# A change to a kernel

A Trainium2 kernel in raw Bass. Each change is traced through the code before it is run; then its result is given, and at the end why.

## The inputs

From the reference program:

~~~python
kernel_name = 'mk_seq_preln_d1_jaxref_r4_102af7'
~~~

The reference program's inputs, by name, type and shape:

~~~text
L0_attn_x: float32 [8, 512, 256]
L0_attn_qkv_w: float32 [768, 256]
L0_attn_out_w: float32 [256, 256]
L0_ffn_w1_w: float32 [1024, 256]
L0_ffn_w1_s: float32 [1024]
L0_ffn_w2_w: float32 [1024, 256]
L0_ffn_w2_s: float32 [1024]
L0_ffn_h1_w: float32 [1024, 1024]
L0_ffn_h1_s: float32 [1024]
L0_ffn_h2_w: float32 [1024, 1024]
L0_ffn_h2_s: float32 [1024]
L0_ffn_w3_w: float32 [256, 1024]
L0_ffn_w3_s: float32 [256]
~~~

## The kernel

This version passes the check below. Parts that the changes do not touch are left out, as marked.

~~~python
import concourse.bass as bass
from concourse import mybir
from contextlib import ExitStack
F32 = mybir.dt.float32
F32R = mybir.dt.float32r
U16 = mybir.dt.uint16
I32 = mybir.dt.int32
ALU = mybir.AluOpType
ACT = mybir.ActivationFunctionType
AX = mybir.AxisListType
P = 128
NB, SEQ, EMB = 8, 512, 256
HEADS, HD = 16, 16
HID = 1024
NT = SEQ // P
NF = EMB // P
NH = HID // P
# ... lines 18 to 23 left out
UNITS = NT * HEADS // UH
# ... lines 25 to 29 left out
SM_RING = 3
STAT_RING = 4
# ... lines 32 to 39 stand in the diff
DEEP = 2 * NH
HALF = SEQ // 2
STEPS = UNITS + NT
SLOTS, SLOT = NH, HID
H1_AT, H2_AT, DN_AT, UP_AT = 0, NH, 2 * NH, 2 * NH + 2
CHUNKS = UP_AT + 4
DN_SLOTS, UP_SLOTS = (0, 1), (2, 3, 4, 5)
FIRST = {0: H1_AT, 1: H1_AT + 1, 2: UP_AT, 3: UP_AT + 1, 4: UP_AT + 2, 5: UP_AT + 3, 6: H1_AT + 6, 7: H1_AT + 7}
OTHERS = [n for n in range(CHUNKS) if n not in FIRST.values()]
CHECKS = (SLOTS + 6) // 2
# ... lines 50 to 61 left out
def layer_kernel(nc, x, qkvT, outT, ffn_w, ffn_s, s3row, rope, mask, small, out):
    x_v = x.rearrange("b (t p) e -> b p t e", p=P)
    out_v = out.rearrange("b (t p) e -> b t p e", p=P)
    qk_scratch = [[nc.dram_tensor(f"qk_scratch{c % 2}{f}", (2, PAIRS // NF, P, SEQ), F32, kind="Internal").ap()
                   for f in range(NF)] for c in range(2)]
    w_scratch = nc.dram_tensor("w_scratch", (P, CHUNKS * SLOT), F32, kind="Internal").ap()
    W_UP, W_H1 = 0, 2 * NF * HID
    W_H2 = W_H1 + NH * HID
    W_DN = W_H2 + NH * HID
    def chunk_of_weights(n):
        if n < DN_AT:
            layer, m = divmod(n, NH)
            at = (W_H1, W_H2)[layer]
            return ffn_w[:, at:at + NH * HID].rearrange("p (k o) -> p k o", o=HID)[:, :, m * P:(m + 1) * P]
        if n < UP_AT:
            at = W_DN + (n - DN_AT) * SLOT
            return ffn_w[:, at:at + SLOT].rearrange("p (k o) -> p k o", o=P)
        m = 2 * (n - UP_AT)
        return ffn_w[:, W_UP:W_H1].rearrange("p (u o) -> p u o", o=HID)[:, :, m * P:(m + 2) * P]
    ctx = ExitStack()
    with ctx:
        def sem(name):
            return ctx.enter_context(nc.semaphore(name))
# ... lines 85 to 88 left out
        def sb(name, shape, dt=F32, at=None):
            size = 4
            for n in shape[1:]:
                size *= n
            if at is None:
                at = used[0]
                used[0] = (at + size + 31) // 32 * 32
                assert used[0] <= base + arena_bytes, (name, used[0] - base, arena_bytes)
            return nc.alloc_sbuf_tensor_at(name, shape, dt, offset=at)
        W = sb("W", [P, SLOTS, SLOT], F32R)
        a_at = used[0]
        a_hi = sb("a_hi", [P, NH, SEQ], F32R)
        a_lo = sb("a_lo", [P, NH, SEQ], F32R)
        b_at = used[0]
        b_hi = sb("b_hi", [P, NH, SEQ], F32R)
        b_lo = sb("b_lo", [P, NH, SEQ], F32R)
        a_sum = sb("a_sum", [P, NH, SEQ], at=a_at)
        a_act = sb("a_act", [P, NH, SEQ], at=a_at + NH * SEQ * 4)
        b_sum = sb("b_sum", [P, NH, SEQ], at=b_at)
        b_act = sb("b_act", [P, NH, SEQ], at=b_at + NH * SEQ * 4)
        x2_hi = sb("x2_hi", [P, NF, SEQ], F32R, at=b_at)
        x2_lo = sb("x2_lo", [P, NF, SEQ], F32R, at=b_at + NF * SEQ * 4)
        silu = sb("silu", [P, 4, HALF], at=b_at + 2 * NF * SEQ * 4)
        stage_a = sb("stage_a", [P, SLOTS, SLOT], at=a_at)
        stage_b = sb("stage_b", [P, 6, SLOT], at=b_at + 2 * NF * SEQ * 4)
        Ks = sb("Ks", [P, PAIRS, SEQ], F32R)
# ... lines 115 to 119 left out
        x_in = sb("x_in", [P, NT, EMB])
        rot = sb("rot", [P, 2, SEQ], at=x_at)
        x1 = sb("x1", [P, NT, EMB])
# ... lines 123 to 129 stand in the diff
        k_at = used[0]
        k = sb("k", [P, NF, SEQ])
        xn2 = sb("xn2", [P, NT, EMB], at=k_at)
        v_even = sb("v_even", [P, NT, EMB])
        v_odd = sb("v_odd", [P, NT, EMB])
        split = sb("split", [P, 4, SEQ], F32R)
        split_first = sb("split_first", [P, 4, SEQ], F32R, at=pt_at)
        inv_sum = sb("inv_sum", [P, EMB])
        rinv_wide = sb("rinv_wide", [P, HEADS, HD])
        Vg = sb("Vg", [HEADS * NGLOB, EMB])
# ... lines 140 to 158 left out
        low_sum = sb("low_sum", [P, CHECKS + 1])
        low_all = sb("low_all", [P, 1])
        exact_int = sb("exact_int", [1, 1], I32)
        qkv_w = sb("qkv_w", [P, NF, 3 * EMB])
        out_w = sb("out_w", [P, NF, EMB])
        scales = sb("scales", [P, 4, NH])
        s3 = sb("s3", [P, EMB])
        cos_sin = sb("cos_sin", [P, 2, SEQ])
# ... lines 167 to 169 left out
        at = 0
        ident = consts[:, at:at + P]
        at += P
        headmask = consts[:, at:at + HPT]
        at += HPT
        minus_half = consts[:, at:at + 1]
        at += 1
        assert at + UH * NGLOB + 4 * UH == small.shape[1]
# ... lines 178 to 183 left out
        def v_bank(b, t):
            if b == 1:
                return bank[t // 2][:, t % 2 * EMB:(t % 2 + 1) * EMB]
            return bank[4 + t % 2][:, 0:EMB]
        def parts_of(b, f):
            return split_first if (b, f) == (0, 1) else split
        consts_loaded = sem("consts_loaded")
# ... lines 191 to 196 stand in the diff
        h1_staged = [sem(f"h1_staged{n}") for n in range(2)]
        up_staged = sem("up_staged")
        dn_staged = sem("dn_staged")
        h2_staged = [sem(f"h2_staged{n}") for n in range(NH // 2)]
        w_placed = sem("w_placed")
        late_seen = sem("late_seen")
# ... lines 203 to 206 left out
        split_saved = [[sem(f"split_saved{f}{kind}") for kind in "qk"] for f in range(NF)]
# ... lines 208 to 211 left out
        low_summed = sem("low_summed")
# ... lines 213 to 269 left out
        mul_done = sem("mul_done")
# ... lines 271 to 275 left out
        deep_split = sem("deep_split")
        down_done = sem("down_done")
# ... lines 278 to 284 stand in the diff
            return r + 2 < NB
        def tile_at(n, lag):
# ... lines 287 to 289 left out
        def _(sp):
            def save_split(b, f, kind):
                sp.wait_ge(split_done, 2 * NF * b + 2 * f + kind + 1)
                if b >= 2:
                    if kind:
# ... lines 295 to 304 stand in the diff
                used = UNITS * b + GROUPS * (t - 1) + GROUPS // NF * (f + 1)
                wait(sp, s_done, 2 * used)
                pairs = slice(f * PAIRS // NF, (f + 1) * PAIRS // NF)
                for half in range(2):
                    rows = slice(half * PARTS * HD, (half + 1) * PARTS * HD)
                    sp.dma_start(Qs[rows, pairs, half, :].bitcast(F32),
                                 qk_scratch[b % 2][f][0].rearrange("s p c -> p s c")[rows, :, t * P:(t + 1) * P])\
                        .then_inc(q_stacked[f], 16)
            def load_keys(b, f):
                sp.wait_ge(split_saved[f][1], 16 * SAVES * (b + 1))
                wait(sp, s_done, HALVES * b)
                sp.dma_start(Ks[:, f * PAIRS // NF:(f + 1) * PAIRS // NF, :].bitcast(F32),
                             qk_scratch[b % 2][f][1].rearrange("s p c -> p s c")).then_inc(k_stacked[f], 16)
            def load_first_stacks(b):
                for f in range(NF):
                    load_queries(b, 0, f)
                    load_keys(b, f)
            def save_weights(n):
                src = chunk_of_weights(n)
                sp.dma_start(w_scratch[:, n * SLOT:(n + 1) * SLOT].rearrange("p (k o) -> p k o", o=src.shape[2]), src)\
                    .then_inc(scratch_written[n], 16)
            def load_weights(n, slot):
                sp.wait_ge(scratch_written[n], 16)
                sp.dma_start(W[:, slot, :].bitcast(F32), w_scratch[:, n * SLOT:(n + 1) * SLOT])\
                    .then_inc(w_loaded[slot], 16)
            def load_x(b):
                wait(sp, rope_done, 2 * NF * b)
                sp.dma_start(x_in[:, :, :], x_v[b]).then_inc(x_loaded, 16)
            def load_x1(b):
                if b:
                    sp.wait_ge(y_copied, 16 * b)
                    sp.wait_ge(xn2_done, NT * b)
                sp.dma_start(x1[:, :, :], x_v[b]).then_inc(x1_loaded, 16)
            def store_y(b):
                for t in range(NT):
                    sp.wait_ge(y_done, NT * b + t + 1)
                    sp.dma_start(out_v[b, t], y_acc[:, t, :]).then_inc(y_stored, 16)
            def copy_x1(b):
                if b:
                    sp.wait_ge(y_stored, 16 * NT * b)
                else:
                    sp.wait_ge(low_summed, CHECKS + 1)
                sp.wait_ge(x1_added, NT * (b + 1))
                sp.dma_start(y_acc[:, :, :], x1[:, :, :]).then_inc(y_copied, 16)
            def beside_attention(r):
                deep = max(r, 0) * DEEP
                shift = 0 if r >= 0 else SHIFT
                for n in range(UNITS):
                    if has_a(r) and n % 2 and n < LATER:
                        load_queries(r + 1, n // GROUPS + 1, n % GROUPS // 2)
                    if r >= 0:
                        sp.wait_ge(deep_done, deep + n + 1)
                        if n < NH:
                            load_weights(H2_AT + n, n)
                        elif n - NH in DN_SLOTS:
                            load_weights(DN_AT + n - NH, n - NH)
                        elif r + 1 < NB:
                            if n - NH in UP_SLOTS:
                                load_weights(UP_AT + UP_SLOTS.index(n - NH), n - NH)
                            else:
                                load_weights(H1_AT + n - NH, n - NH)
                    if r == 0 and 4 <= n < 4 + SLOTS:
                        save_weights(FIRST[n - 4])
                    if r >= 0 and has_q(r):
                        if n in (4, 5, 6, 7):
                            save_split(r + 2, (n - 4) // 2, n % 2)
                        if n == 8 and r + 3 < NB:
                            load_x(r + 3)
# ... lines 373 to 378 stand in the diff
                            save_weights(OTHERS[2 * n - 28])
                            save_weights(OTHERS[2 * n - 27])
                if has_q(r):
                    load_first_stacks(r + 2)
            sp.dma_start(x_in[:, :, :], x_v[0]).then_inc(x_loaded, 16)
            sp.dma_start(consts[:, :], small).then_inc(consts_loaded, 16)
            sp.dma_start(qkv_w[:, :, :], qkvT).then_inc(qkv_loaded, 16)
            sp.dma_start(cos_sin[:, :, :], rope).then_inc(rope_loaded, 16)
# ... lines 387 to 403 stand in the diff
            for r in range(NB):
                if r:
                    sp.wait_ge(down_done, NT * r)
# ... lines 407 to 410 left out
                if r + 1 < NB:
                    load_x1(r + 1)
                sp.wait_ge(gated_done, GATED * (r + 1))
                for slot in UP_SLOTS:
                    load_weights(H1_AT + slot, slot)
                beside_attention(r)
            store_y(NB - 1)
            sp.wait_ge(y_stored, 16 * NT * NB)
        @block.tensor
        def _(pe):
# ... lines 421 to 449 left out
            def qk_projection(r, n):
                b, f, kind = r + 2, n // 2, n % 2
# ... lines 452 to 455 left out
                col = kind * EMB + f * P
# ... lines 457 to 470 left out
            def v_projection(r, tiles=range(NT)):
                b = r + 2
                for t in tiles:
# ... lines 474 to 476 left out
                    elif t < 2:
# ... lines 478 to 480 left out
                    for kk in range(NF):
                        mm = nc.tensor.matmul(v_bank(b, t), xnT[:, kk, t * P:(t + 1) * P],
                                              qkv_w[:, kk, 2 * EMB:3 * EMB], start=(kk == 0), stop=(kk == NF - 1))
                    mm.then_inc(v_done, 1)
            def values_of_first(r):
# ... lines 486 to 488 left out
                for kk in range(NF):
                    mm = nc.tensor.matmul(MISC[0:HEADS * NGLOB, 0:EMB],
                                          xnG[:, kk, :, :].rearrange("p h j -> p (h j)"),
                                          qkv_w[:, kk, 2 * EMB:3 * EMB], start=(kk == 0), stop=(kk == NF - 1))
                mm.then_inc(vg_done, 1)
            def scores(a, n):
# ... lines 495 to 499 left out
                if a == 0 and n == 0:
                    pe.wait_ge(q_zeroed, 2)
# ... lines 502 to 508 stand in the diff
                for half in range(2):
                    for c2 in range(2):
# ... lines 511 to 537 left out
            def weighted_values(a, n):
                i, g = n // GROUPS, n % GROUPS
                f = g * UH // HPT
                pe.wait_ge(cur_kept, UNITS * a + n + 1)
                if i:
                    pe.wait_ge(prev_kept, LATER * a + n - GROUPS + 1)
                if g == 0:
                    wait(pe, pv_kept, NT * a + i)
                out = bank[7][:, f * P:(f + 1) * P]
                v = (v_even, v_odd)[g % 2]
                for side in ((1, 0) if i else (1,)):
                    for c in range(UH):
                        col = f * P + 32 * c
                        mm = nc.tensor.matmul(out[32 * c:32 * c + 32, :], v[:, i - 1 + side, col:col + 32],
                                              PT[:, n % 2, side, c, :], start=(g == 0 and side == 1),
                                              stop=(g == GROUPS - 1 and side == (0 if i else 1) and i < 2),
                                              skip_group_check=True)
                if g == GROUPS - 1:
                    if i > 1:
                        pe.wait_ge(vg_kept, a + 1)
                        pe.wait_ge(glob_kept, 2 * a + i - 1)
                        for f in range(NF):
                            mm = nc.tensor.matmul(bank[7][:, f * P:(f + 1) * P], Vg[:, f * P:(f + 1) * P], PgT[:, :],
                                                  start=False, stop=(f == NF - 1), skip_group_check=True)
                    pe.wait_ge(rinv_spread, NT * a + i + 1)
                    for f in range(NF):
                        mm = nc.tensor.transpose(
                            bank[7][:, EMB + f * P:EMB + (f + 1) * P],
                            rinv_wide[:, f * HPT:(f + 1) * HPT, :].rearrange("p h d -> p (h d)"), ident)
                mm.then_inc(pv_done, 1)
            def out_projection(r, i):
# ... lines 569 to 574 stand in the diff
                mm.then_inc(o_done, 1)
            def ln2_transposes(r, i):
                a = r + 1
                misc_free(r, f"n{i}")
                pe.wait_ge(xn2_done, NT * a + i + 1)
                for f in range(NF):
                    mm = nc.tensor.transpose(MISC[:, f * P:(f + 1) * P], xn2[:, i, f * P:(f + 1) * P], ident)
                mm.then_inc(ln2_turned, 1)
            def gated_tile(r, s, general):
                half, m = s // NH, s % NH
                if s < 4:
                    if r:
                        pe.wait_ge(y_done, NT * (r - 1) + s + 1)
                    elif s == 0:
                        pe.wait_ge(s_free, HALVES)
                    elif s == 2:
                        pe.wait_ge(v_kept, 2 * NT * 2)
                else:
                    pe.wait_ge(mul_done, GATED * r + s - 3)
                if m == 0:
                    pe.wait_ge(x2lo_done, NT * r + NT // 2 * (half + 1))
                slot = UP_SLOTS[m // 2]
                if half == 0 and m % 2 == 0:
                    if r:
                        pe.wait_ge(w_loaded[slot], 16 * 3 * r)
                    elif m == 0:
                        pe.wait_ge(w_placed, SLOTS)
                cols = slice(half * HALF, (half + 1) * HALF)
                for u in range(2):
                    for kk in range(NF):
                        col = ((u * NF + kk) * 2 + m % 2) * P
                        lhsT = W[:, slot, col:col + P]
                        for part, h in enumerate((x2_hi, x2_lo)):
# ... lines 608 to 610 left out
                            mm = nc.tensor.matmul(bank[DOWN_BANKS[s % 4]][:, u * HALF:(u + 1) * HALF],
                                                  lhsT.bitcast(F32) if general else lhsT, rhs,
                                                  start=(kk == 0 and part == 0), stop=(kk == NF - 1 and part == 1))
                mm.then_inc(gated_done, 1)
            def deep_quarter(r, n, quarter, general):
# ... lines 616 to 624 stand in the diff
                    elif m in UP_SLOTS:
                        pe.wait_ge(w_loaded[m], 16 * (3 * r + 1 + layer))
                    else:
                        wait(pe, w_loaded[m], 16 * (2 * r + layer))
                for kk in (2 * quarter, 2 * quarter + 1):
                    if n == 0:
                        pe.wait_ge(up_split, GATED * r + NH + kk + 1)
# ... lines 632 to 634 left out
                    for part, h in enumerate((h_hi, h_lo)):
# ... lines 636 to 638 left out
                        mm = nc.tensor.matmul(bank[n % 2][:, :], lhsT.bitcast(F32) if general else lhsT, rhs,
                                              start=(kk == 0 and part == 0), stop=(kk == NH - 1 and part == 1))
                if quarter == 3:
                    mm.then_inc(deep_done, 1)
            def down_tile(r, t, general):
                if t < 2:
                    if has_a(r):
                        pe.wait_ge(s_free, HALVES * (r + 2))
                    else:
                        pe.wait_ge(mul_done, GATED * (r + 1))
# ... lines 649 to 653 left out
                for kk in range(NH):
                    if t == 0:
                        pe.wait_ge(deep_split, DEEP * r + NH + kk + 1)
                    rhs = W[:, kk // 4, kk % 4 * EMB:(kk % 4 + 1) * EMB]
                    for part, h in enumerate((a_hi, a_lo)):
# ... lines 659 to 661 left out
                        mm = nc.tensor.matmul(bank[DOWN_BANKS[t]][:, 0:EMB], lhsT,
                                              rhs.bitcast(F32) if general else rhs,
                                              start=(kk == 0 and part == 0), stop=(kk == NH - 1 and part == 1))
                mm.then_inc(down_done, 1)
# ... lines 666 to 672 stand in the diff
                    deep_quarter(r, n, 0, general)
                if with_a and 0 <= t < UNITS:
                    turn_cur(a, t)
                if with_f and n < DEEP:
# ... lines 677 to 690 stand in the diff
                    down_tile(r, n - DEEP, general)
                if with_q and nq in LN1_STEPS:
# ... lines 693 to 697 left out
                if with_a:
# ... lines 699 to 702 left out
                    if n in (UNITS + 1, UNITS + 2):
                        ln2_transposes(r, n - UNITS)
            def beside_attention(r, general, first=0):
                for n in range(first, STEPS):
                    step(r, n, general)
                    if r == -1 and n >= UNITS:
                        v_projection(r, [n - UNITS])
                if has_q(r):
                    if r >= 0:
                        v_projection(r)
                    values_of_first(r)
# ... lines 714 to 729 left out
            exact = pe.value_load(exact_int[0:1, 0:1], min_val=0, max_val=1)
            def rounds(general):
# ... lines 732 to 738 stand in the diff
            with pe.If(exact):
                rounds(False)
# ... lines 741 to 743 left out
        def _(act):
# ... lines 745 to 748 left out
            def split_hi(r, n):
                b, f, kind = r + 2, n // 2, n % 2
                act.wait_ge(rope_done, 2 * NF * b + n + 1)
                if (b, f) == (1, 0):
                    act.wait_ge(split_saved[0][kind], 16 * SAVES)
                elif b:
                    act.wait_ge(split_saved[1 - f][kind], 16 * SAVES * (b + f))
                nc.scalar.activation(parts_of(b, f)[:, 2 * kind, :], (q, k)[kind][:, f, :], ACT.Copy,
                                     scale=SPLIT_SCALE[kind]).then_inc(qkhi_done, 1)
            def keep_v(r):
# ... lines 759 to 763 left out
                for t in range(NT):
                    act.wait_ge(v_done, NT * b + (t | 1 if b == 1 else t) + 1)
                    for unit, v in enumerate((v_even, v_odd)):
# ... lines 767 to 791 left out
            def gelu(r, layer, part):
                m0, m1 = GELU_TILES[part]
# ... lines 794 to 797 left out
            def keep_x2hi(a, i):
                act.wait_ge(ln2_turned, NT * a + i + 1)
# ... lines 800 to 818 stand in the diff
                        act.wait_ge(h1_staged[n // 2], 16)
                    elif n == 4:
                        act.wait_ge(up_staged, 16)
                    elif n == 6:
                        act.wait_ge(dn_staged, 16)
                    words = stage_a[:, 2 * n:2 * n + 2, :] if n < SLOTS // 2 else stage_b[:, 2 * n - SLOTS:2 * n - SLOTS + 2, :]
                    words = words.rearrange("p s c -> p (s c)").bitcast(U16)
                    halves = words[:, 0:4 * SLOT:2]
                else:
                    act.wait_ge(late_seen, SLOTS - 1)
                    halves = seen[:, :].bitcast(U16)[:, 0:2 * SLOT:2]
                wait(act, low_summed, n)
                nc.scalar.activation(halves if n == CHECKS else junk[:, :], halves, ACT.Copy,
                                     accum_out=low_sum[:, n:n + 1]).then_inc(low_summed, 1)
            def gated(r):
                def up_hi(s):
                    half, m = s // NH, s % NH
                    cols = slice(half * HALF, (half + 1) * HALF)
                    act.wait_ge(mul_done, GATED * r + s + 1)
                    nc.scalar.copy(a_hi[:, m, cols], a_act[:, m, cols]).then_inc(uphi_done, 1)
                for s in range(GATED):
                    act.wait_ge(gated_done, GATED * r + s + 1)
                    if s >= 4:
                        act.wait_ge(mul_done, GATED * r + s - 3)
                    nc.scalar.activation(silu[:, s % 4, :], bank[DOWN_BANKS[s % 4]][:, 0:HALF], ACT.Silu,
# ... lines 844 to 850 stand in the diff
                a, with_a, with_q, with_f = r + 1, has_a(r), has_q(r), r >= 0
                for n in range(STEPS):
                    nq = n if r >= 0 else n - SHIFT
                    if r == -1:
                        stage_later(n)
                    if with_q and nq - 1 in LN1_STEPS:
                        keep_xnT(r, nq - 1 - LN1_STEPS[0])
                    if with_q and 0 <= nq - QK_STEP - 2 < 2 * NF:
                        split_hi(r, nq - QK_STEP - 2)
                    if with_f and n in (NH, 2 * NH):
                        gelu(r, n // NH - 1, 3)
                    if with_a:
                        if n == 14:
                            keep_globals(a, 0)
                        if n < UNITS:
                            exponentials(a, n)
                        if GROUPS <= n - T_LAG < UNITS:
                            keep_prev(a, n - T_LAG)
                        if n == UNITS:
                            keep_x2hi(a, 0)
                        if n == UNITS + 1:
                            keep_globals(a, 1)
                        if n in (UNITS + 2, UNITS + 3):
                            keep_x2hi(a, n - UNITS - 1)
                    if with_f and n % NH == 4 and n < 2 * NH:
                        gelu(r, n // NH, 0)
                    if with_f and n % NH == 6 and n < 2 * NH:
# ... lines 878 to 885 stand in the diff
                    keep_v(r)
            act.wait_ge(x_loaded, 16)
# ... lines 888 to 893 stand in the diff
            split_hi(-2, 1)
            check_weights(0)
            split_hi(-2, 2)
            check_weights(1)
            split_hi(-2, 3)
# ... lines 899 to 906 stand in the diff
        @block.vector
        def _(dve):
# ... lines 909 to 918 left out
            def rotary(b, n):
                dst = (q, k)[n % 2][:, n // 2, :]
# ... lines 921 to 923 left out
                nc.vector.tensor_tensor(dst, qk_bank(b, n)[:, :], cos_sin[:, 0, :], ALU.mult).then_inc(cos_done, 1)
                nc.vector.stream_shuffle(rot[:, n % 2, :], qk_bank(b, n)[:, :], [p ^ 1 for p in range(32)])\
                    .then_inc(rot_done, 1)
            def split_lo(b, n):
                f, kind = n // 2, n % 2
                dve.wait_ge(qkhi_done, 2 * NF * b + n + 1)
                nc.vector.scalar_tensor_tensor(parts_of(b, f)[:, 2 * kind + 1, :], (q, k)[kind][:, f, :],
                                               SPLIT_SCALE[kind], parts_of(b, f)[:, 2 * kind, :].bitcast(F32), ALU.mult, ALU.subtract)\
                    .then_inc(split_done, 1)
            def global_keys(b):
                dve.wait_ge(rope_done, 2 * NF * (b + 1))
                nc.vector.tensor_tensor(
                    Kg[:, :, :, :], k[:, :, 0:NGLOB].unsqueeze(2).broadcast_to([P, NF, HPT, NGLOB]),
                    headmask.unsqueeze(1).unsqueeze(3).broadcast_to([P, NF, HPT, NGLOB]), ALU.mult).then_inc(kg_done, 1)
# ... lines 938 to 949 left out
            def keep_vg(b):
# ... lines 951 to 953 left out
                nc.vector.tensor_tensor(
                    Vg[:, :].rearrange("p (h d) -> p h d", d=HD),
                    MISC[0:HEADS * NGLOB, 0:EMB].rearrange("p (h d) -> p h d", d=HD),
                    vg_mask[:, :].unsqueeze(2).broadcast_to([HEADS * NGLOB, HEADS, HD]), ALU.mult).then_inc(vg_kept, 1)
            def masked_min(a, n):
# ... lines 959 to 962 left out
                elif n >= SM_RING:
# ... lines 964 to 981 left out
            def keep_cur(a, n):
                dve.wait_ge(cur_turned, UNITS * a + n + 1)
                wait(dve, pv_done, UNITS * a + n - 1)
                if a == 0 and n == 0:
                    for kind in range(2):
                        dve.wait_ge(split_saved[1][kind], 16 * SAVES)
                nc.vector.tensor_copy(PT[:, n % 2, 1, :, :].rearrange("p c q -> p (c q)"), bank[5][:, :])\
                    .then_inc(cur_kept, 1)
            def keep_heads(a, i):
                dve.wait_ge(pv_done, UNITS * a + GROUPS * (i + 1))
                nc.vector.tensor_copy(inv_sum[:, :], bank[7][:, EMB:2 * EMB]).then_inc(inv_done, 1)
                dve.wait_ge(inv_done, NT * a + i + 1)
                nc.vector.tensor_tensor(featT[:, :, i * P:(i + 1) * P],
                                        bank[7][:, 0:EMB].rearrange("p (f q) -> p f q", f=NF),
                                        inv_sum[:, :].rearrange("p (f q) -> p f q", f=NF), ALU.mult)\
                    .then_inc(pv_kept, 1)
            def residual(a, i):
# ... lines 999 to 1001 left out
                nc.vector.tensor_tensor(x1[:, i, :], x1[:, i, :], MISC[:, 0:EMB], ALU.add).then_inc(x1_added, 1)
# ... lines 1003 to 1010 left out
            def keep_x2lo(a, i):
                dve.wait_ge(x2hi_done, NT * a + i + 1)
                nc.vector.tensor_tensor(
                    x2_lo[:, :, i * P:(i + 1) * P], MISC[:, 0:EMB].rearrange("p (f q) -> p f q", f=NF),
                    x2_hi[:, :, i * P:(i + 1) * P].bitcast(F32), ALU.subtract).then_inc(x2lo_done, 1)
            def keep_sum(r, n):
                layer, m = n // NH, n % NH
                dve.wait_ge(deep_done, DEEP * r + n + 1)
                nc.vector.tensor_scalar((b_sum, a_sum)[layer][:, m, :], bank[n % 2][:, :],
                                        scales[:, 2 + layer, m:m + 1], None, ALU.mult).then_inc(sum_kept, 1)
            def finish_y(r, t):
                ps = bank[DOWN_BANKS[t]][:, 0:EMB]
                dve.wait_ge(down_done, NT * r + t + 1)
                nc.vector.tensor_tensor(ps, ps, s3[:, :], ALU.mult).then_inc(down_scaled, 1)
                if t == 0:
                    dve.wait_ge(y_copied, 16 * (r + 1))
                dve.wait_ge(down_scaled, NT * r + t + 1)
# ... lines 1028 to 1041 stand in the diff
                nc.vector.tensor_reduce(low_all[:, :], low_sum[:, :], AX.X, ALU.max).then_inc(low_found, 1)
            def no_low_bits():
                dve.wait_ge(low_added, 1)
                nc.vector.tensor_scalar(exact_int[:, :], bank[0][0:1, 0:1], 0.0, None, ALU.is_ge).then_inc(low_ready, 1)
            def gated(r):
                for s in range(GATED):
                    half, m = s // NH, s % NH
                    if s == 2:
                        ln2_apply(r, NT - 1)
                    dve.wait_ge(silu_done, GATED * r + s + 1)
# ... lines 1052 to 1058 stand in the diff
                for n in range(STEPS):
                    nq = n if r >= 0 else n - SHIFT
# ... lines 1061 to 1068 left out
                    if with_a:
# ... lines 1070 to 1075 left out
                        if 0 <= n - T_LAG < UNITS:
                            keep_cur(a, n - T_LAG)
# ... lines 1078 to 1089 left out
                    if with_q:
# ... lines 1091 to 1097 left out
                            split_lo(b, nq - QK_STEP - 2)
                        if nq == GS_STEP:
# ... lines 1100 to 1107 stand in the diff
                    residual(a, NT - 1)
                if with_f:
# ... lines 1110 to 1125 left out
            split_lo(0, 2 * NF - 1)
            keep_global_scores(0)
# ... lines 1128 to 1135 stand in the diff
        @block.gpsimd
        def _(pool):
# ... lines 1138 to 1145 left out
            def spread_first(b):
                pool.wait_ge(xnT_done, NF * b + 1)
                wait(pool, vg_done, b)
                nc.gpsimd.tensor_copy(xnG[:, :, :, :], xnT[:, :, 0:NGLOB].unsqueeze(2).broadcast_to([P, NF, HEADS, NGLOB]))\
                    .then_inc(xg_done, 1)
            def rotary(b, n):
                dst = (q, k)[n % 2][:, n // 2, :]
# ... lines 1153 to 1157 left out
                nc.gpsimd.tensor_tensor(dst, dst, rot[:, n % 2, :], ALU.add).then_inc(rope_done, 1)
# ... lines 1159 to 1163 left out
            def spread_rinv(a, i):
                pool.wait_ge(rinv_done, NT * a + i + 1)
                wait(pool, pv_done, UNITS * a + GROUPS * i)
                nc.gpsimd.tensor_copy(rinv_wide[:, :, :], rinv[:, :].unsqueeze(2).broadcast_to([P, HEADS, HD]))\
                    .then_inc(rinv_spread, 1)
            def place_global(a, n):
# ... lines 1170 to 1174 left out
                elif a:
# ... lines 1176 to 1194 left out
            def place_weights(slot):
                if slot in UP_SLOTS:
                    pool.wait_ge(up_staged, 16)
                    j = UP_SLOTS.index(slot)
                    src = stage_b[:, 0:4, j * 2 * P:(j + 1) * 2 * P]
                else:
                    for n in range(2):
                        pool.wait_ge(h1_staged[n], 16)
                    src = stage_a[:, :, slot * P:(slot + 1) * P]
                nc.gpsimd.tensor_copy(W[:, slot, :].rearrange("p (k o) -> p k o", o=src.shape[2]), src).then_inc(w_placed, 1)
            def deep_lo(r, layer, part):
                hi, lo, full = ((b_hi, b_lo, b_act), (a_hi, a_lo, a_act))[layer]
                pool.wait_ge(gelu_done, 2 * len(GELU_TILES) * r + len(GELU_TILES) * layer + part + 1)
                for m in range(*GELU_TILES[part]):
                    nc.gpsimd.tensor_tensor(lo[:, m, :], full[:, m, :], hi[:, m, :].bitcast(F32), ALU.subtract)\
                        .then_inc(deep_split, 1)
            def gated(r):
                ln2(r, NT - 1)
                for s in range(GATED):
                    half, m = s // NH, s % NH
                    cols = slice(half * HALF, (half + 1) * HALF)
                    pool.wait_ge(uphi_done, GATED * r + s + 1)
                    nc.gpsimd.tensor_tensor(a_lo[:, m, cols], a_act[:, m, cols], a_hi[:, m, cols].bitcast(F32),
                                            ALU.subtract).then_inc(up_split, 1)
            def beside_attention(r):
# ... lines 1220 to 1227 stand in the diff
                    if with_a:
                        if 2 * GROUPS <= n + 1 < UNITS:
                            place_global(a, n + 1)
                        if (i := tile_at(n, 5)) is not None:
                            spread_rinv(a, i)
                        if n < UNITS + 1 and (i := tile_at(n, 8)) is not None:
                            ln2(a, i)
                            if r >= 0 and i < 2:
                                ln2_apply(a, i)
                        if r == -1 and n in (14, 15):
                            ln2_apply(a, n - 14)
                    if with_q and nq == 0:
                        ln1(b)
                    if with_q and nq == QK_STEP:
                        spread_first(b)
                    if with_q and 0 <= nq - QK_STEP - 1 < 2 * NF:
                        rotary(b, nq - QK_STEP - 1)
                    if with_f and n % NH == 5 and n < 2 * NH:
                        deep_lo(r, n // NH, 0)
                    if with_f and n % NH == 6 and n < 2 * NH:
                        deep_lo(r, n // NH, 1)
                    if with_a and 2 * GROUPS <= n - 1 < UNITS:
                        pack_global(a, n - 1)
                    if with_q and n == UNITS:
                        take_global_scores(b)
            for unit, v in enumerate((v_odd, v_even)):
# ... lines 1254 to 1256 left out
            for half in range(2):
                rows = slice((1 - half) * PARTS * HD, (2 - half) * PARTS * HD)
                wait(pool, q_zeroed, half)
                nc.gpsimd.memset(Qs[rows, :, half, :].bitcast(F32), 0.0).then_inc(q_zeroed, 1)
# ... lines 1261 to 1267 left out
            for slot in range(SLOTS):
                if slot not in UP_SLOTS:
                    place_weights(slot)
            take_global_scores(0)
            beside_attention(-1)
            for r in range(NB):
                gated(r)
                beside_attention(r)
def rope_tables(np):
    inv_freq = (np.float32(1.0) / np.float32(10000.0)
                ** (np.arange(0, HD, 2, dtype=np.float32) / np.float32(HD))).astype(np.float32)
    freqs = np.outer(np.arange(SEQ, dtype=np.float32), inv_freq).astype(np.float32)
# ... lines 1280 to 1284 left out
def masks(np):
    qi, kj = np.arange(P)[:, None], np.arange(P)[None, :]
    before, own = np.where(kj >= qi, 0.0, FAR_OFF), np.where(kj <= qi, 0.0, FAR_OFF)
    before_1 = np.where((kj >= qi) | (kj < NGLOB), 0.0, FAR_OFF)
    window = np.stack([np.concatenate([before, own], 1), np.concatenate([before_1, own], 1)], 1).astype(np.float32)
    rows = np.arange(P)
    headmask = np.where(rows[:, None] // HD == np.arange(HPT)[None, :], -SCALE, 0.0).astype(np.float32)
# ... lines 1292 to 1300 left out
def kernel(**inputs):
# ... lines 1302 to 1310 left out
    qkv = np.concatenate([qkv[:2 * EMB], qkv[2 * EMB:][order]], 0)
    ffn_w = np.concatenate([tiled(given[f"L0_ffn_{n}_w"].T).reshape(P, -1) for n in ("w1", "w2", "h1", "h2", "w3")], 1)
    ffn_s = np.stack([given[f"L0_ffn_{n}_s"].reshape(NH, P).T for n in ("w1", "w2", "h1", "h2")], 1)
    window, small = masks(np)
    arrays = {
        "x": given["L0_attn_x"], "qkvT": tiled(qkv.T), "outT": tiled(given["L0_attn_out_w"].T[order]),
        "ffn_w": ffn_w, "ffn_s": ffn_s, "s3row": given["L0_ffn_w3_s"].reshape(1, EMB),
# ... lines 1318 to 1321 left out
    for name, a in arrays.items():
        feed[f"in_{name}"] = np.ascontiguousarray(a)
        args.append(nc.dram_tensor(f"in_{name}", a.shape, mybir.dt.from_np(a.dtype), kind="ExternalInput").ap())
    args.append(nc.dram_tensor("y", (NB, SEQ, EMB), F32, kind="ExternalOutput").ap())
# ... lines 1326 to 1328 left out
~~~

## The check

Each version is built for the chip and then run in the instruction-level simulator with its race detector on. The run must end, and the outputs must be finite and agree with the reference within bounds. A version can fail by a data race, a semaphore race, a deadlock, NaN or inf, wrong values, a read of memory that it has not written, or a refusal by the build. The simulator fills memory that was never written with NaN and refuses most reads of bytes that still belong to an earlier tile. The race detector takes semaphore waits and drains, with what follows from them, as order. Queue order serves between TensorE's matmuls and transposes, except in the row-tile case below; on another engine it does not order a compute instruction's write after an earlier compute instruction's read, whatever the distance. It also counts as data races, when nothing orders them, two engines on one PSUM bank and 32-partition quadrant, reads included; two matmuls from different row tiles of one tiling mode into one bank and quadrant; and two Pool instructions in which different Q7 cores both read or both write the same 16 partitions, the cores being counted from each operand's start partition. A wait on an engine's compute instruction covers its earlier compute instructions. Most reads of SBUF or PSUM bytes last written under another tensor's name are refused, padding included.

## Change 1, to the kernel above

~~~diff
--- before.py
+++ after.py
@@ -32,8 +32,7 @@
 PARTS = 4
 PAIRS = HEADS // 2
 SPLIT_SCALE = (-SCALE, 1.0)
-Q_PARTS, K_PARTS = (0, 0, 1, 1), (2, 3, 2, 3)
-SAVES = PARTS
+SAVES = 2
 T_LAG, PV_LAG = 2, 3
 HALVES = 2 * UNITS
 GATED = 2 * NH
@@ -123,7 +122,7 @@
         y_at = used[0]
         y_acc = sb("y_acc", [P, NT, EMB])
         junk = sb("junk", [P, 2 * SLOT], U16, at=y_at)
-        seen = sb("seen", [P, SLOT], I32, at=y_at)
+        seen = sb("seen", [P, SLOT], I32, at=a_at)
         featT = sb("featT", [P, NF, SEQ])
         xnT = sb("xnT", [P, NF, SEQ])
         q = sb("q", [P, NF, SEQ])
@@ -191,6 +190,7 @@
         qkv_loaded = sem("qkv_loaded")
         rope_loaded = sem("rope_loaded")
         msk_loaded = sem("msk_loaded")
+        out_loaded = sem("out_loaded")
         attn_loaded = sem("attn_loaded")
         scratch_written = [sem(f"scratch_written{n}") for n in range(CHUNKS)]
         w_loaded = [sem(f"w_loaded{n}") for n in range(SLOTS)]
@@ -278,7 +278,7 @@
         down_scaled = sem("down_scaled")
         y_done = sem("y_done")
         block = ctx.enter_context(nc.Block())
-        N_CONST = 3
+        N_CONST = 2
         def has_a(r):
             return r + 1 < NB
         def has_q(r):
@@ -295,10 +295,11 @@
                         sp.wait_ge(k_stacked[f], 16 * (b - 1))
                     else:
                         sp.wait_ge(q_stacked[f], 32 * NT * (b - 1))
-                rows = qk_scratch[b % 2][f][kind].rearrange("s (e a d) c -> a s e d c", e=2, a=PARTS)
-                for part, source in enumerate((Q_PARTS, K_PARTS)[kind]):
-                    sp.dma_start(rows[part].rearrange("s e d c -> (s e) d c"),
-                                 parts_of(b, f)[:, source, :].bitcast(F32)).then_inc(split_saved[f][kind], 16)
+                rows = qk_scratch[b % 2][f][kind].rearrange("s (p i j) c -> i j (s p) c", i=2, j=2)
+                for source in range(2):
+                    dst = rows[:, source] if kind else rows[source]
+                    sp.dma_start(dst.rearrange("r p c -> p r c"), parts_of(b, f)[:, 2 * kind + source, :].bitcast(F32)
+                                 .unsqueeze(1).broadcast_to([P, 2, SEQ])).then_inc(split_saved[f][kind], 16)
             def load_queries(b, t, f):
                 if t == 0:
                     sp.wait_ge(split_saved[f][0], 16 * SAVES * (b + 1))
@@ -373,6 +374,12 @@
                     if r == -1:
                         if n in (9, 11, 12, 13):
                             save_split(1, n // 12, int(n in (11, 13)))
+                        if n == 2:
+                            sp.dma_start(out_w[:, :, :], outT).then_inc(out_loaded, 16)
+                            load_x1(0)
+                        if n == 4:
+                            sp.dma_start(scales[:, :, :], ffn_s).then_inc(attn_loaded, 16)
+                            sp.dma_start(s3[:, :], s3row.broadcast_to([P, EMB])).then_inc(attn_loaded, 16)
                         if n == 12:
                             load_x(2)
                         if n >= 14:
@@ -387,17 +394,12 @@
             sp.dma_start(msk[:, :, :], mask).then_inc(msk_loaded, 16)
             for kind in range(2):
                 save_split(0, 0, kind)
-            save_split(0, 1, 0)
-            load_queries(0, 0, 0)
-            load_keys(0, 0)
-            save_split(0, 1, 1)
-            load_queries(0, 0, 1)
-            load_keys(0, 1)
-            sp.dma_start(out_w[:, :, :], outT).then_inc(attn_loaded, 16)
-            sp.dma_start(scales[:, :, :], ffn_s).then_inc(attn_loaded, 16)
-            sp.dma_start(s3[:, :], s3row.broadcast_to([P, EMB])).then_inc(attn_loaded, 16)
+            for kind in range(2):
+                save_split(0, 1, kind)
+            for f in range(NF):
+                load_queries(0, 0, f)
+                load_keys(0, f)
             load_x(1)
-            load_x1(0)
             beside_attention(-1)
             for n in OTHERS[4:]:
                 save_weights(n)
@@ -502,7 +504,7 @@
                 if n:
                     pe.wait_ge(s_free, HALVES * a + 2 * n)
                 elif a:
-                    pe.wait_ge(mul_done, GATED * a)
+                    pe.wait_ge(mul_done, GATED * a - 2)
                 else:
                     pe.wait_ge(rot_done, 2 * NF)
                 lo = 0 if i else P
@@ -569,6 +571,8 @@
                 a = r + 1
                 misc_free(r, f"o{i}")
                 pe.wait_ge(pv_kept, NT * a + i + 1)
+                if a == 0 and i == 0:
+                    pe.wait_ge(out_loaded, 16)
                 for f in range(NF):
                     mm = nc.tensor.matmul(MISC[:, 0:EMB], featT[:, f, i * P:(i + 1) * P], out_w[:, f, :],
                                           start=(f == 0), stop=(f == NF - 1))
@@ -616,9 +620,9 @@
                 layer, m = n // NH, n % NH
                 h_hi, h_lo = ((a_hi, a_lo), (b_hi, b_lo))[layer]
                 if quarter == 0:
-                    if n == 0:
-                        pe.wait_ge(mul_done, GATED * (r + 1))
-                    elif n >= 2:
+                    if n < 2:
+                        pe.wait_ge(mul_done, GATED * (r + 1) - 1 + n)
+                    else:
                         pe.wait_ge(sum_kept, DEEP * r + n - 1)
                     if m in DN_SLOTS:
                         wait(pe, w_loaded[m], 16 * (3 * r + layer))
@@ -666,7 +670,7 @@
             def step(r, n, general):
                 nq = n if r >= 0 else n - SHIFT
                 a, with_a, with_q, with_f = r + 1, has_a(r), has_q(r), r >= 0
-                t, u = n - T_LAG, n - PV_LAG
+                t = n - T_LAG
                 if with_a and n < UNITS:
                     scores(a, n)
                 if with_f and n < DEEP:
@@ -677,14 +681,16 @@
                     deep_quarter(r, n, 1, general)
                 if with_a and 0 <= t < UNITS:
                     turn_prev(a, t)
-                if with_a and n == UNITS:
-                    ln2_transposes(r, 0)
                 if with_a and n == UNITS + 1:
                     turn_globals(r, 1)
                 if with_f and n < DEEP:
                     deep_quarter(r, n, 2, general)
-                if with_a and 0 <= u < UNITS:
-                    weighted_values(a, u)
+                if with_a and n % 2 == 0:
+                    for u in (n - PV_LAG - 1, n - PV_LAG):
+                        if 0 <= u < UNITS:
+                            weighted_values(a, u)
+                if with_a and n == UNITS:
+                    ln2_transposes(r, 0)
                 if with_f and n < DEEP:
                     deep_quarter(r, n, 3, general)
                 if with_f and n >= DEEP:
@@ -732,7 +738,7 @@
                 beside_attention(-1, general, KNOWN)
                 for r in range(NB):
                     for s in range(GATED):
-                        if s == 3:
+                        if s == 5:
                             ln2_transposes(r - 1, NT - 1)
                         gated_tile(r, s, general)
                     beside_attention(r, general)
@@ -800,19 +806,16 @@
                 nc.scalar.copy(x2_hi[:, :, i * P:(i + 1) * P],
                                MISC[:, 0:EMB].rearrange("p (f q) -> p f q", f=NF)).then_inc(x2hi_done, 1)
             def stage_later(n):
-                if n == 0:
-                    act.dma_start(stage_b[:, 0:4, :].rearrange("p s c -> p (s c)"), ffn_w[:, W_UP:W_H1])\
-                        .then_inc(up_staged, 16)
                 if n == 1:
+                    act.wait_ge(low_summed, SLOTS // 2)
+                    act.wait_ge(w_placed, 4)
+                if n in (1, 3, 5, 7):
+                    j = n // 2
+                    act.dma_start(stage_a[:, 2 * j:2 * j + 2, :].rearrange("p s c -> p (s c)"),
+                                  ffn_w[:, W_H2 + 2 * j * SLOT:W_H2 + 2 * (j + 1) * SLOT]).then_inc(h2_staged[j], 16)
+                if n == 9:
                     act.dma_start(stage_b[:, 4:6, :].rearrange("p s c -> p (s c)"), ffn_w[:, W_DN:W_DN + 2 * SLOT])\
                         .then_inc(dn_staged, 16)
-                if 2 <= n < 2 + NH // 2:
-                    j = n - 2
-                    if j == 0:
-                        act.wait_ge(low_summed, SLOTS // 2)
-                        act.wait_ge(w_placed, 4)
-                    act.dma_start(stage_a[:, 2 * j:2 * j + 2, :].rearrange("p s c -> p (s c)"),
-                                  ffn_w[:, W_H2 + 2 * j * SLOT:W_H2 + 2 * (j + 1) * SLOT]).then_inc(h2_staged[j], 16)
             def check_weights(n):
                 if n < CHECKS:
                     if n % 2 == 0 and n < 4:
@@ -844,7 +847,7 @@
                                          scale=scales[:, 0, s % NH:s % NH + 1]).then_inc(silu_done, 1)
                     if s:
                         up_hi(s - 1)
-                    if s == 2:
+                    if s == 4:
                         keep_x2hi(r, NT - 1)
                 up_hi(GATED - 1)
             def beside_attention(r):
@@ -878,8 +881,10 @@
                         gelu(r, n // NH, 1)
                     if with_f and n % NH == 7 and n < 2 * NH:
                         gelu(r, n // NH, 2)
-                    if r == -1 and n in (4, 5, 6):
-                        check_weights(n)
+                    if r == -1 and n in (2, 4):
+                        check_weights(SLOTS // 2 + n // 2 - 1)
+                    if r == -1 and n == 11:
+                        check_weights(CHECKS - 1)
                     if r == -1 and n == 13:
                         check_weights(CHECKS)
                 if with_q:
@@ -888,6 +893,7 @@
             for n in range(2):
                 act.dma_start(stage_a[:, 4 * n:4 * n + 4, :].rearrange("p s c -> p (s c)"),
                               ffn_w[:, W_H1 + 4 * n * SLOT:W_H1 + 4 * (n + 1) * SLOT]).then_inc(h1_staged[n], 16)
+            act.dma_start(stage_b[:, 0:4, :].rearrange("p s c -> p (s c)"), ffn_w[:, W_UP:W_H1]).then_inc(up_staged, 16)
             keep_xnT(-2, 0)
             keep_xnT(-2, 1)
             split_hi(-2, 0)
@@ -899,8 +905,8 @@
             keep_v(-2)
             check_weights(2)
             check_weights(3)
+            beside_attention(-1)
             act.wait_ge(attn_loaded, 16 * N_CONST)
-            beside_attention(-1)
             for r in range(NB):
                 gated(r)
                 beside_attention(r)
@@ -1028,14 +1034,12 @@
                 nc.vector.tensor_tensor(y_acc[:, t, :], y_acc[:, t, :], ps, ALU.add).then_inc(y_done, 1)
             def look_at_late(j):
                 if j == 1:
-                    dve.wait_ge(low_summed, CHECKS)
                     dve.wait_ge(h2_staged[0], 16)
                 else:
                     dve.wait_ge(late_seen, j - 1)
                     if j % 2 == 0:
                         dve.wait_ge(h2_staged[j // 2], 16)
-                words = [stage_a[:, i, :].bitcast(I32) for i in (0, j)]
-                nc.vector.tensor_tensor(seen[:, :], words[0] if j == 1 else seen[:, :], words[1], ALU.bitwise_or)\
+                nc.vector.tensor_tensor(seen[:, :], seen[:, :], stage_a[:, j, :].bitcast(I32), ALU.bitwise_or)\
                     .then_inc(late_seen, 1)
             def low_bits():
                 dve.wait_ge(low_summed, CHECKS + 1)
@@ -1052,7 +1056,7 @@
                     nc.vector.scalar_tensor_tensor(a_act[:, m, half * HALF:(half + 1) * HALF],
                                                    bank[DOWN_BANKS[s % 4]][:, HALF:SEQ], scales[:, 1, m:m + 1],
                                                    silu[:, s % 4, :], ALU.mult, ALU.mult).then_inc(mul_done, 1)
-                    if s == 2:
+                    if s == 4:
                         keep_x2lo(r, NT - 1)
             def beside_attention(r):
                 a, b, with_a, with_q, with_f = r + 1, r + 2, has_a(r), has_q(r), r >= 0
@@ -1100,8 +1104,8 @@
                             global_keys(b)
                         if n == UNITS:
                             take_global_min(b)
-                    if r == -1 and 1 <= n - 5 < SLOTS:
-                        look_at_late(n - 5)
+                    if r == -1 and 1 <= n - 4 < SLOTS:
+                        look_at_late(n - 4)
                     if r == -1 and n == KNOWN - 1:
                         no_low_bits()
                 if with_a:
@@ -1128,8 +1132,8 @@
             take_global_min(0)
             keep_vg(0)
             dve.wait_ge(msk_loaded, 16)
+            beside_attention(-1)
             dve.wait_ge(attn_loaded, 16 * N_CONST)
-            beside_attention(-1)
             for r in range(NB):
                 gated(r)
                 beside_attention(r)
@@ -1220,8 +1224,8 @@
                 a, b, with_a, with_q, with_f = r + 1, r + 2, has_a(r), has_q(r), r >= 0
                 for n in range(STEPS):
                     nq = n if r >= 0 else n - SHIFT
-                    if r == -1 and n in (4, 5, 6, 7):
-                        place_weights(UP_SLOTS[n - 4])
+                    if r == -1 and n in (1, 2, 3, 4):
+                        place_weights(UP_SLOTS[n - 1])
                     if with_f and n in (NH, 2 * NH):
                         deep_lo(r, n // NH - 1, 2)
                         deep_lo(r, n // NH - 1, 3)
~~~

### Trace

1. The hunks in order.
- `SAVES` goes from 4 to 2; `Q_PARTS`, `K_PARTS` go.
- `seen` moves from `y_at` to `a_at`, over `stage_a` slot 0.
- New semaphore `out_loaded`; `N_CONST` goes from 3 to 2.
- `save_split`: two broadcast DMAs and a new row layout in `qk_scratch`.
- SP: `out_w` and `load_x1(0)` move to round -1, n=2; `scales`, `s3` to n=4; the prologue saves and loads are reordered.
- PE `scores`: `mul_done` threshold lowered by 2. `out_projection` waits on `out_loaded`. `deep_quarter` n=0,1 wait for 16(r+1)-1+n.
- PE `step`: `weighted_values` paired on even n; `ln2_transposes(r, 0)` follows them; the last transpose moves to s=5.
- ACT: `stage_later` reordered; the up staging goes to the prologue; `keep_x2hi` at s=4; checks at n=2, 4, 11, 13; the `attn_loaded` wait moves later.
- DVE: `look_at_late` works in place, drops `low_summed >= CHECKS`, runs one step earlier; `keep_x2lo` at s=4; the `attn_loaded` wait moves later.
- Pool: `place_weights` for the up slots at n=1..4.

2. Constants. NH=8, DEEP=GATED=16, CHECKS=7, SLOTS=8. `LATER`/`GROUPS//2` indexing and `n == 14` fit GROUPS=4, UNITS=16, STEPS=20; the definitions of `UH`, `GROUPS` and `LATER` are left out.

3. The name `seen`. It is [P,1024] I32, 4096 bytes per partition at `a_at`, exactly `stage_a[:, 0, :]`. Who writes those bytes before the first read? `stage_later(1)` issues `act.dma_start(stage_a[:, 0:2, :]..., W_H2...)` with `h2_staged[0]`, under the name `stage_a`. In DVE round -1, n=5 gives j=1: `dve.wait_ge(h2_staged[0], 16)`, then `tensor_tensor(seen[:, :], seen[:, :], stage_a[:, 1, :]...)`. The old code read `words[0]`, a view of `stage_a`, at j=1 and wrote `seen` first. The new code reads `seen` as its first access. The only write under `seen` is this instruction's own output, plus the n=13 check after it. The check refuses most reads of bytes last written under another tensor's name.

4. Does the passing code alias in a way that weakens this? `gelu` and `up_hi` use aliases at `a_at`: `a_act` is written by DVE and read as `a_act`; `a_hi` is written by `up_hi` and read as `a_hi`; `a_sum` is written by `keep_sum`. `a_lo` is written by Pool before PE reads it. Every printed read follows a write under its own name. The read in step 3 has no such write, so the refusal comes at DVE step 5 of round -1 on every schedule that gets there.

5. Ordering around that write, had it been allowed. ACT's `check_weights(0)` read of `stage_a` slots 0-1 precedes `act.wait_ge(low_summed, 4)`; Pool's reads precede `w_placed >= 4` (slots 0, 1, 6, 7 are placed in the prologue, in Pool order before the up slots). The DMA follows both waits, DVE follows the DMA. No race arises there.

6. Is step 3 reached: the scratch layout. Per (f, kind) there are 4 pairs × 128 rows = 512 rows. `"s (p i j) c"` gives p=32, so source partition q=(s,p) lands on rows 4q+2i+j. For queries `rows[source]` fixes i: hi, hi, lo, lo. For keys `rows[:, source]` fixes j: hi, lo, hi, lo. These are the old pairings (0,0,1,1) and (2,3,2,3). Within a pair, p=0..15 (first head) covers rows 0..63 and p=16..31 rows 64..127, matching `rows = slice(half*64, ...)` in `load_queries`. Each destination element is named once; only the source repeats, which the Trainium skill, DMA: Bandwidth & Descriptors, permits. The SBUF source keeps partitions in dim 0. Each save posts 2×16=32 = 16·SAVES, and every printed wait uses `16 * SAVES`.

7. Prologue order on SP. `save_split(0,1,1)` waits `split_done >= 4`, now before `load_queries(0,0,0)`. `split_lo` needs `qkhi_done`, and `split_hi` for b=0 waits only on `rope_done`; (0,1) uses `split_first`. No printed wait there depends on the stack loads.

8. ACT in round -1. n=1: `low_summed >= 4` comes from prologue checks 0..3; `w_placed >= 4` from Pool's prologue, which needs `h1_staged` (issued earlier by ACT) and `take_global_scores` only afterwards. n=2: check 4 waits `up_staged`, now issued in the prologue. n=4: check 5 (`stage_b` 2-3, same DMA). n=9 issues the dn staging; n=11 check 6 waits `dn_staged` and `low_summed >= 6`. n=13 waits `late_seen >= 7`, given at DVE n=11, which needs `h2_staged[3]` from ACT n=7. No cycle. `stage_b` overlaps only `silu` and `b_*`, unused until round 0.

9. Moved loads. SP at n=2 of round -1 follows `load_queries` at n=1, waiting `s_done` from PE's first scores, which need neither `out_w` nor `x1`. `out_loaded` gets one 16; `attn_loaded` gets two, 32 = 16·N_CONST. ACT and DVE read `scales` and `s3` only in `gated`, `keep_sum`, `finish_y`, after their moved waits. The `x1_loaded` wait in `residual` is left out. The diff removes no PE wait on `attn_loaded`.

10. Paired `weighted_values`. Even n takes u=n-4 and n-3: n=4 gives 0,1; n=18 gives 14,15; n=2 gives none; all 16 are issued. PT slot u%2 is rewritten by `keep_cur(u+2)` after `pv_done >= u+1`. At n=4 PE runs `turn_cur(2)`, then u=0,1 needing `cur_kept >= 2`: `keep_cur(1)` waits `pv_done >= 0`. `keep_cur(2)` waits `pv_done >= 1`. At n=5, `turn_cur(3)` presumably waits for bank 5 to be kept by `keep_cur(2)`, now possible; its lines are left out. At n=6, u=3 needs `cur_kept >= 4`, needing `pv_done >= 2`, met at n=4. u=3 also needs `rinv_spread`, whose timing rests on `tile_at`, left out. The effects of `misc_free` on the moved `ln2_transposes` are left out as well.

11. Lowered `mul_done` waits. `scores` at n=0 now waits for s≤13; s=12,13 use `DOWN_BANKS[0]`, `[1]`, which the `s_free` waits in `gated_tile` and `down_tile` tie to the score banks. `deep_quarter` writes bank 0 after s=14 (`DOWN_BANKS[2]`) and bank 1 after s=15. `DOWN_BANKS` is left out. These waits matter only from round 0, after step 3.

12. Last transpose at s=5 on PE, kept at s=4 on ACT and DVE. PE issues it before `gated_tile(5)`, after tile 4 (needs `mul_done >= 1`). ACT's `keep_x2hi` waits `ln2_turned`, needing `xn2_done` from `ln2_apply` at DVE s=2. `x2lo_done >= 4` is needed at s=8. The chain resolves.

13. Weighing. The printed prologue and the early steps of round -1 close without a race or cycle. The certain fault is step 3: at j=1, `seen` is read over bytes that the `h2_staged[0]` DMA last wrote as `stage_a`. It falls at DVE step 5 of round -1 on every schedule, ahead of the possible bank questions of step 11 and most of step 10. The forecast is a refused read of memory belonging to another tensor.

Verdict before the run: it reads memory that it has not written, or goes out of bounds (chance of passing: 6 in 100).

### Result

The version read memory that it had not written, or went out of bounds.

~~~text
RuntimeError: Attempt to read data for sbuf tensor seen_72 (id: 30) accessed memory that's potentially conflicting with
  - stage_a_61 (line 96, 
~~~

## Trying a fix

Step 3 found it: the refused tensor `seen` is the operand read at j=1, over `stage_a` slot 0; the message is cut after line 96. The first read needs the name `stage_a`; the output may stay `seen`, keeping the new address.

~~~diff
--- before.py
+++ after.py
@@ -1040,5 +1040,6 @@
                     if j % 2 == 0:
                         dve.wait_ge(h2_staged[j // 2], 16)
-                nc.vector.tensor_tensor(seen[:, :], seen[:, :], stage_a[:, j, :].bitcast(I32), ALU.bitwise_or)\
+                words = [stage_a[:, i, :].bitcast(I32) for i in (0, j)]
+                nc.vector.tensor_tensor(seen[:, :], words[0] if j == 1 else seen[:, :], words[1], ALU.bitwise_or)\
                     .then_inc(late_seen, 1)
             def low_bits():
~~~

At j=1 both inputs are read as `stage_a`, which the DMA behind `h2_staged[0]` wrote. The output covers slot 0 exactly, element for element, and every later read of `seen` follows that write. No space or semaphore count changes. The risk is a second fault that the refusal hid: the paired `weighted_values`, the moved `ln2_transposes`, or the lowered `mul_done` waits, all of which rest partly on left-out lines. The visible counts close, so a pass is likelier than not. Chance of passing: 77 in 100.

The patched version passed the check.

The run confirms that `seen` may be written over `stage_a` slot 0 once the first read is made as `stage_a`. The patch only quieted the check: address, bytes, waits and values are as before, and nothing of the change is given up. The paired `weighted_values` and lowered `mul_done` waits passed only together with the rest, so neither is proven alone; the patched version was not run on a chip.

## Why change 1 failed

The check's stated rule refuses most reads of bytes last written under another tensor's name, however complete the waits. Before the change `seen` lay at `y_at`, and j=1 read `words[0]`, a view of `stage_a`, so `seen` was written before any read of it. By the code, the refused read follows the DMA's full count of 16 and fetches the intended slot 0 weights, so only the checker objects; a chip was not run.

The trace in hindsight. Step 3 decided it. Step 4 goes beyond the printed lines at "Every printed read follows a write under its own name": `deep_lo` reads `b_act` and `b_hi`, or for layer 1 `a_act` and `a_hi`, after a wait on `gelu_done`, and the body of `gelu` is left out. The sentence is not shown false, since the starting kernel passed the same check. Steps 2, 7, 9, 10 and 11 rested on left-out lines; step 10's "presumably waits" was a guess. The trace named no second fault. The patched version leaves the paired `weighted_values` and the lowered `mul_done` waits untouched and passes, so those doubts close for the simulator's check.

To carry over. When a change moves an SBUF alias onto another tensor's bytes, or makes an instruction read the alias where it read the other tensor, find the last writer of those bytes before each read through the alias and check the tensor name it wrote under. The check refuses most reads under a different name even when the waits are complete.
